# A change to a kernel

A Trainium2 kernel in raw Bass. Each change is traced through the code before it is run; then its result is given, and at the end why.

## The inputs

From the reference program:

~~~python
kernel_name = 'mk_gnn_resnorm_d4_gnn_r64_39b743'
~~~

The reference program's inputs, by name, type and shape:

~~~text
x: float32 [50000, 128]
src: int32 [25000]
dst: int32 [25000]
edge_weight: float32 [25000]
edge_weight1: float32 [25000, 1]
L0_gnn_W_edge: float32 [257, 128]
L0_gnn_b_edge: float32 [128]
L0_gnn_W_node: float32 [256, 128]
L0_gnn_b_node: float32 [128]
L1_gnn_q_w0: float32 [128, 128]
L1_gnn_q_b0: float32 [128]
L1_gnn_k_w0: float32 [128, 128]
L1_gnn_k_b0: float32 [128]
L1_gnn_v_w0: float32 [128, 128]
L1_gnn_v_b0: float32 [128]
L1_gnn_s_w0: float32 [128, 128]
L1_gnn_s_b0: float32 [128]
L1_gnn_q_w1: float32 [128, 128]
L1_gnn_q_b1: float32 [128]
L1_gnn_k_w1: float32 [128, 128]
L1_gnn_k_b1: float32 [128]
L1_gnn_v_w1: float32 [128, 128]
L1_gnn_v_b1: float32 [128]
L1_gnn_s_w1: float32 [128, 128]
L1_gnn_s_b1: float32 [128]
L2_gnn_W_l: float32 [128, 128]
L2_gnn_b_l: float32 [128]
L2_gnn_W_r: float32 [128, 128]
L2_gnn_b_r: float32 [128]
L2_gnn_W_e: float32 [1, 128]
L2_gnn_att: float32 [4, 32]
L2_gnn_bias: float32 [128]
L2_gnn_ln_w: float32 [128]
L2_gnn_ln_b: float32 [128]
L3_gnn_W: float32 [128, 128]
~~~

## The kernel

This version passes the check below. Parts that the changes do not touch are left out, as marked.

~~~python
from contextlib import ExitStack
import concourse.bass as bass
from concourse import mybir
from concourse.alu_op_type import AluOpType as ALU
F32 = mybir.dt.float32
BF16 = mybir.dt.bfloat16
I32 = mybir.dt.int32
U8 = mybir.dt.uint8
ACT = mybir.ActivationFunctionType
AX_X = mybir.AxisListType.X
P = 128
NODES, EDGES = 50000, 25000
TILE = 512
STEPS = 49
EDGE_ROWS = STEPS * TILE
NODE_ROWS = 2 * STEPS * TILE
TABLE_ROWS = NODE_ROWS + EDGE_ROWS
COLS = EDGE_ROWS // P
HALF = COLS // 2
# ... lines 20 to 24 left out
ROW_SLOTS, EARLY_TILES = 3, 12
class Tile:
    def __init__(self, i, c):
        self.i, self.c = i, c
        self.n = ROUND * i + c
        self.slot = self.at(2)
        self.half = self.turn(2)
    def at(self, slots):
        return self.c % slots
    def turn(self, slots):
        return ROUND // slots * self.i + (self.c - self.c % slots) // slots
class Step:
    def __init__(self, i, c):
        self.i, self.c = i, c
    def tile(self, lag):
        t = Tile(self.i, self.c - lag)
        return None if isinstance(t.n, int) and not 0 <= t.n < STEPS else t
    def group(self, lag):
        g = Tile(self.i, self.c - lag)
        if isinstance(g.n, int) and not 0 <= g.n <= STEPS:
            return None, 0, 0
        return g, (0 if self.tile(lag) else 2), (3 if self.tile(lag + 1) else 2)
def run_steps(eng, lag, step):
    for c in range(ROUND):
        step(Step(0, c))
    with eng.Fori(1, STEPS // ROUND) as i:
        for c in range(ROUND):
            step(Step(i, c))
    for c in range(STEPS - STEPS % ROUND, STEPS + lag):
        step(Step(0, c))
# ... lines 55 to 59 left out
def wait(eng, sem, value):
    if not (isinstance(value, int) and value <= 0):
        eng.wait_ge(sem, value)
def quarters(ap):
    return [ap[:, P * j:P * (j + 1)] for j in range(TILE // P)]
def edge_index(columns, n, j):
    return bass.IndirectOffsetOnAxis(ap=columns[:, 4 * n + j:4 * n + j + 1], axis=0)
def by_row(ap):
    return ap.rearrange("p (j f) -> p j f", f=P)
def edge_rows(table, n):
    return table[bass.ds(NODE_ROWS + n * TILE, TILE), :].rearrange("(j p) f -> p j f", p=P)
# ... lines 71 to 74 left out
def names_of_weights():
    return ["w_src", "w_dst", "w_node", "w_red", "q0", "k0", "v0", "s0", "q1", "k1", "v1", "s1",
            "w_l", "w_r", "w3t", "ident", "center", "heads8", "blocks4"]
# ... lines 78 to 80 left out
def setup(nc, io, h):
    with ExitStack() as ctx:
        ctx.enter_context(nc.cleanup_on_exit())
        sem = lambda name: nc.alloc_semaphore("i_" + name)
        sb = lambda name, shape, dt=F32: ctx.enter_context(nc.sbuf_tensor("i_" + name, shape, dt))
        bank = lambda name: ctx.enter_context(nc.psum_tensor("i_" + name, [P, TILE], F32))
        src_slots, past_slots = 6, 3
        dst_next, same, at_end = (sb(n, [P, COLS], I32) for n in ("dst_next", "same", "at_end"))
        here, prior = sb("here", [HALF, 2 * P], I32), sb("prior", [HALF, 2 * P], I32)
# ... lines 90 to 96 stand in the diff
        blocks = sb("blocks", [HALF, 4, P], BF16)
        block_first = sb("block_first", [HALF, 2])
        place_i, place = sb("place_i", [P, 2], I32), sb("place", [P, 2], BF16)
        per_block = sb("per_block", [HALF, 2], BF16)
# ... lines 101 to 103 left out
        is_found, to_edge = sb("is_found", [P, COLS]), sb("to_edge", [P, COLS])
        rev, rev_before = sb("rev", [HALF, 2 * P], I32), sb("rev_before", [HALF, 2 * P], I32)
        rev_row = sb("rev_row", [HALF, 2 * P], I32)
        goes_on, begins, zeros = (sb(n, [HALF, 2 * P]) for n in ("goes_on", "begins", "zeros"))
        found, unfound, flip = sb("found", [HALF, 2 * P]), sb("unfound", [HALF, 2 * P]), sb("flip", [P, P])
        ends_row, carry, carry_col = sb("ends_row", [1, 2 * COLS]), sb("carry", [1, COLS + 1]), sb("carry_col", [HALF, 2])
# ... lines 110 to 112 left out
        src_landed = [sem(f"src_landed{s}") for s in range(src_slots)]
        (indexed, loaded, numbered, chain, rows_zero, src1_ready, up_ready, masks_ready, masks_stored, conts_landed,
         src1_turned, src1_kept, src1_stored, firsts_ready, up_turned, tables_ready, past_ready, block_ready, hit_ready,
         place_ready, chunks_ready, chunk_ends, carry_ready, carry_cols, whole_ready, rows_turned, rows_kept,
         rows_flipped, sum_ready, mean_ready) = map(sem, (
# ... lines 118 to 166 left out
        def _(dve):
            links = [0]
            def link(ins):
                links[0] += 1
                ins.then_inc(chain, 1)
                dve.wait_ge(chain, links[0])
# ... lines 173 to 177 left out
            nc.vector.memset(last_dst[:, 0:1], 0.0)
# ... lines 179 to 185 left out
            nc.vector.tensor_tensor(goes_here[:, :], here[:, :], prior[:, :], ALU.is_equal).then_inc(masks_ready, 1)
            link(nc.vector.tensor_scalar(dst1[:, :], h.dst_i[:, :], 1.0, None, ALU.add))
            link(nc.vector.tensor_tensor(same[:, :], h.dst_i[:, :], dst_next[:, :], ALU.is_equal))
            dve.wait_ge(src1_turned, 1)
# ... lines 190 to 197 stand in the diff
            nc.vector.tensor_tensor(up_lo[:, :], step_up[:, :], up_hi[:, :], ALU.subtract).then_inc(up_ready, 1)
            link(nc.vector.scalar_tensor_tensor(out=at_end[:, :], in0=same[:, :], scalar=float(1 << 20),
                                                in1=h.dst_i[:, :], op0=ALU.mult, op1=ALU.add))
# ... lines 201 to 203 left out
            link(nc.vector.tensor_tensor(goes_on[:, :], rev[:, :], rev_before[:, :], ALU.is_equal))
            link(nc.vector.tensor_scalar(begins[:, :], goes_on[:, :], -1.0, 1.0, ALU.mult, ALU.add))
# ... lines 206 to 211 left out
            def compare(n):
                dve.wait_ge(src_landed[n % src_slots], 16 * (n // src_slots + 1))
# ... lines 214 to 234 left out
            dve.wait_ge(place_ready, STEPS)
            ends = psw[:, 0:2 * COLS].rearrange("p (c k) -> p k c", k=2)
# ... lines 237 to 277 left out
        def _(pe):
            ident, one = h.w["ident"], ones[0:1, 0:1]
# ... lines 280 to 320 left out
            for k, x in enumerate((found, unfound)):
                for g in range(2):
                    at = COLS * k + HALF * g
# ... lines 324 to 372 left out
def store_group(sp, g, a, b, t, table, xo, out_ready, node_stored, edge_stored):
# ... lines 374 to 378 left out
    if b == 3:
        e = Tile(g.i, g.c - 1)
        sp.dma_start(edge_rows(table, e.n), by_row(xo[:, g.slot, 2, :])).then_inc(edge_stored[e.slot], 16)
def all_stored(sp, node_stored, edge_stored):
    for s in range(2):
        sp.wait_ge(node_stored[s], 16 * tiles_in_slot(s))
        sp.wait_ge(edge_stored[s], 16 * tiles_in_slot(s))
def gather_dst(pool, io, h, k):
    n, j = divmod(k, 4)
    s = n % EARLY_TILES
    pool.indirect_dma_start(out=quarters(h.xd0[:, s, :])[j], out_offset=None, in_=io["x0"],
                            in_offset=edge_index(h.dst_i, n, j)).then_inc(h.xd0_landed[s], 16)
# ... lines 391 to 393 left out
def gather_src(pool, io, h, k):
    n, j = divmod(k, 4)
    s = n % ROW_SLOTS
    pool.indirect_dma_start(out=quarters(h.xs0[:, s, :])[j], out_offset=None, in_=io["x0"],
                            in_offset=edge_index(h.src_i, n, j)).then_inc(h.xs0_landed[s], 16)
def layer0(nc, io, h):
    with ExitStack() as ctx:
        ctx.enter_context(nc.cleanup_on_exit())
        sem = lambda name: nc.alloc_semaphore("e_" + name)
        sb = lambda name, shape, dt=F32: ctx.enter_context(nc.sbuf_tensor(name, shape, dt))
        ps = lambda name, banks: ctx.enter_context(nc.psum_tensor(name, [P, banks, TILE], F32))
# ... lines 405 to 407 left out
        xn, nodeT = sb("xn", [P, 2, 2, TILE]), sb("nodeT", [P, 2, 2, TILE])
# ... lines 409 to 412 left out
        var, lnv, rstd = sb("var", [P, 2, 12]), sb("lnv", [P, 12]), sb("rstd", [P, 2, 12])
        xo, xb = sb("xo", [P, 2, 3, TILE]), sb("xb", [P, 2, 2, TILE])
        psT, psZ, psY, psE = ps("psT", 2), ps("psZ", 1), ps("psY", 3), ps("psE", 2)
        node_landed, erow_landed, node_stored, edge_stored, xb_stored = [
            [sem(f"{n}{s}") for s in range(2)] for n in (
# ... lines 418 to 427 stand in the diff
            def step(t):
                n = t.tile(0).n
                pool.wait_ge(e_turned, n + 1)
                soon = n + ROW_SLOTS
                if soon < STEPS:
                    pool.wait_ge(h.xs0_landed[soon % ROW_SLOTS], 64 * (soon // ROW_SLOTS))
                    for j in range(4):
                        gather_src(pool, io, h, 4 * soon + j)
                for k in range(dst_rows_by(n), dst_rows_by(n + 1)):
                    pool.wait_ge(h.xd0_landed[k // 4 % EARLY_TILES], 64 * (k // 4 // EARLY_TILES))
                    gather_dst(pool, io, h, k)
            run_written_out(0, step)
# ... lines 440 to 445 stand in the diff
                    s = now.slot
                    wait(sp, n_turned, now.n - 1)
                    sp.dma_start(xn[:, s, :, :], node_rows(x0, now.n)).then_inc(node_landed[s], 16)
                    wait(sp, z_ready, now.n - 1)
                    sp.dma_start(erow[0:1, s, :], io["ew"][:, bass.ds(now.n * TILE, TILE)]).then_inc(erow_landed[s], 16)
                store_group(sp, g, a, b, t, x1, xo, out_ready, node_stored, edge_stored)
                if g and a == 0:
                    sp.wait_ge(xb_ready, g.n + 1)
# ... lines 454 to 459 stand in the diff
        def _(pe):
            def turned(dst, src):
                for o, x in zip(quarters(dst), quarters(src)):
                    ins = nc.tensor.transpose(o, x, h.w["ident"][:, :])
                return ins
            def centred(dst, src):
                for o, x in zip(quarters(dst), quarters(src)):
                    ins = nc.tensor.matmul(o, x, h.w["center"][:, :], start=True, stop=True)
                return ins
            def turn_edges(e):
                sd, ss = e.at(EARLY_TILES), e.at(ROW_SLOTS)
# ... lines 471 to 474 left out
                turned(psT[:, 1, :], h.xs0[:, ss, :]).then_inc(e_turned, 1)
            def step(t):
                soon, now, last, old = t.tile(-1), t.tile(0), t.tile(1), t.tile(2)
                if now:
# ... lines 479 to 482 left out
                    pe.wait_ge(node_landed[now.slot], 16 * (now.half + 1))
# ... lines 484 to 486 left out
                    pe.wait_ge(erow_landed[now.slot], 16 * (now.half + 1))
                    wait(pe, ce_ready, now.n - 2)
# ... lines 489 to 521 left out
        def _(act):
            nc.scalar.preload_act_table_set(LN_EXP)
            def keep_edges(e):
                act.wait_ge(e_turned, e.n + 1)
                wait(act, te_ready, e.n - edge_slots + 1)
                nc.scalar.activation(edgeT[:, e.at(edge_slots), :, :], psT[:, :, :], ACT.Copy).then_inc(e_kept, 1)
            def step(t):
                soon, now, last, old = t.tile(-1), t.tile(0), t.tile(1), t.tile(2)
# ... lines 530 to 571 left out
        def _(dve):
            nc.vector.memset(erow[:, :, :], 0.0).then_inc(erow_zero, 1)
            def step(t):
# ... lines 575 to 587 left out
                if old:
                    wait(dve, ee_ready, old.n)
                    nc.vector.tensor_tensor(tT[:, 2, :], lr[:, 2, :], edgeT[:, old.at(edge_slots), 0, :],
                                            ALU.add).then_inc(te_ready, 1)
                if now:
# ... lines 593 to 599 left out
                    first = 0.0 if isinstance(now.n, int) and now.n == 0 else red[:, 1 - s, TILE - 1:TILE]
                    nc.vector.tensor_tensor_scan(red[:, s, :], h.cont[:, bass.ds(now.n * TILE, TILE)], msg[:, :],
                                                 first, ALU.mult, ALU.add).then_inc(red_ready, 1)
                if g2:
                    norm_sum(nc, dve, g2, a2, b2, sq, var, sq_ready, var_ready, rstd_ready)
                if g3:
                    dve.wait_ge(rstd_ready, g3.n + 1)
                    e = Tile(g3.i, g3.c - 1)
                    if a3 == 0:
# ... lines 609 to 614 stand in the diff
                                            by_row(cen[:, g3.at(cen_slots), a3:b3, :].rearrange("p b n -> p (b n)")),
                                            scale, ALU.mult).then_inc(out_ready, 1)
                    if a3 == 0:
                        dve.wait_ge(out_ready, g3.n + 1)
                        wait(dve, xb_stored[g3.slot], 16 * g3.half)
                        wide = lambda x: by_row(x.rearrange("p b n -> p (b n)"))
                        nc.vector.tensor_tensor(wide(xb[:, g3.slot, :, :]), wide(xo[:, g3.slot, 0:2, :]),
                                                h.s_b1c[:, :].rearrange("p (o f) -> p o f", o=1).to_broadcast([P, 8, P]),
                                                ALU.add).then_inc(xb_ready, 1)
            run_steps(dve, 4, step)
def gather_pair(nc, pool, h, now, table, xs, xd, src_landed, dst_landed, turned, per_step):
    s = now.slot
    wait(pool, src_landed[s], 64 * now.half)
    wait(pool, dst_landed[s], 64 * now.half)
    wait(pool, turned, per_step * (now.n - 2) + 2)
    for rows, columns, landed in ((xs, h.src_row, src_landed), (xd, h.dst_row, dst_landed)):
# ... lines 631 to 636 stand in the diff
        tag = f"c{layer}_"
        sem = lambda name: nc.alloc_semaphore(tag + name)
        sb = lambda name, shape, dt=F32: ctx.enter_context(nc.sbuf_tensor(tag + name, shape, dt))
        bank = lambda name: ctx.enter_context(nc.psum_tensor(tag + name, [P, TILE], F32))
        table, result = (io["x1"], io["h1"]) if layer == 0 else (io["h1"], io["x2"])
        w_q, w_k, w_v = (h.w[f"{k}{layer}"] for k in "qkv")
        w_s = h.w["s0"] if layer == 0 else h.s1c
# ... lines 644 to 651 stand in the diff
        drop, dropm, c, u, p = (sb(n, [P, TILE]) for n in ("drop", "dropm", "c", "u", "p"))
        pv, den, num = sb("pv", [P, TILE]), sb("den", [P, 2, TILE]), sb("num", [P, 2, TILE])
        lnd, rden, agg = (sb(n, [P, TILE]) for n in ("lnd", "rden", "agg"))
        pre, xo = sb("pre", [P, 2, 3, TILE]), sb("xo", [P, 2, 3, TILE])
        xe = None if layer else sb("xe", [P, 2, TILE])
        x1r = sb("x1r", [P, 2, 3, TILE]) if layer else None
        sq = sb("sq", [P, 3, TILE]) if layer else None
        var, lnv, rstd = sb("var", [P, 2, 12]), sb("lnv", [P, 12]), sb("rstd", [P, 2, 12])
        psT = [bank(f"psT{k}") for k in range(2)]
        psQ, psV, psA = bank("psQ"), bank("psV"), bank("psA")
        psE = [bank(f"psE{k}") for k in range(3)]
        far_landed, src_landed, dst_landed, node_landed, x1n_landed, x1e_landed, node_stored, edge_stored = [
# ... lines 664 to 673 stand in the diff
             "pren_ready", "pree_ready", "sq_ready", "var_ready", "lnv_ready", "rstd_ready", "out_ready"))
# ... lines 675 to 691 stand in the diff
                        wait(sp, m_ready, now.n - 1)
                        sp.dma_start(h.far[:, here], io["far"][:, here].to_broadcast([P, TILE])
                                     ).then_inc(far_landed[s], 16)
                if layer:
                    u0 = t.group(0)[0]
                    if u0:
                        wait(sp, pren_ready, 2 * u0.n - 2)
                        sp.sem_inc(starts_sp, 1)
                        wait(sp, pree_ready, u0.n - 2)
# ... lines 701 to 703 left out
                    if last:
                        sp.dma_start(by_row(x1r[:, u0.slot, 2, :]),
                                     edge_rows(io["x1"], last.n)).then_inc(x1e_landed[last.slot], 16)
                if layer:
                    store_group(sp, g, a, b, t, result, xo, out_ready, node_stored, edge_stored)
                    return
# ... lines 710 to 716 stand in the diff
            run_steps(sp, 3, step)
            all_stored(sp, node_stored, edge_stored)
        @block.tensor
        def _(pe):
            def turn(k, now, rows, landed, count):
                pe.wait_ge(landed, count)
                wait(pe, turned_sb, 4 * now.n + k - 1)
# ... lines 724 to 735 stand in the diff
                    s = now.slot
                    turn(0, now, xs[:, s, :], src_landed[s], 64 * (now.half + 1))
                    turn(1, now, xd[:, s, :], dst_landed[s], 64 * (now.half + 1))
                    pe.wait_ge(turned_sb, 4 * now.n + 2)
                    wait(pe, kq_ready, now.n)
                    nc.tensor.matmul(psQ[:, :], w_q[:, :], xdT[:, s, :], start=True, stop=True).then_inc(q_ready, 1)
                    turn(2, now, xn[:, s, 0, :], node_landed[s], 16 * (now.half + 1))
# ... lines 743 to 766 stand in the diff
            def keep_q(now):
# ... lines 768 to 773 stand in the diff
                for j in range(max(first, 4 * a), min(end, 4 * b)):
                    ins = nc.scalar.activation(quarters(xo[:, g.slot, j // 4, :])[j % 4],
                                               quarters(pre[:, g.slot, j // 4, :])[j % 4], ACT.Copy,
# ... lines 777 to 784 stand in the diff
                        if k == 0:
                            wait(act, v_ready, now.n - 1)
                        else:
                            wait(act, ee_ready, now.n - 1)
                        nc.scalar.activation(dst, psT[k][:, :], ACT.Copy).then_inc(turned_sb, 1)
                if layer and g:
                    if a == 0:
                        act.wait_ge(pren_ready, 2 * g.n + 2)
                    if b == 3:
# ... lines 794 to 800 stand in the diff
                    wait(act, num_ready, last.n)
                    nc.scalar.activation(c[:, :], dropm[:, :], ACT.Exp).then_inc(c_ready, 1)
                    act.wait_ge(u_ready, last.n + 1)
# ... lines 804 to 820 stand in the diff
                        scale_rows(t, g, a, b, 0, 3)
                if last:
                    act.wait_ge(den_ready, last.n + 1)
# ... lines 824 to 826 left out
                    wait(act, agg_ready, last.n)
                    nc.scalar.activation(rden[:, :], lnd[:, :], ACT.Exp, scale=-1.0).then_inc(rden_ready, 1)
                if layer and g:
                    scale_rows(t, g, a, b, 3, 12).then_inc(out_ready, 1)
                if now and not layer:
# ... lines 832 to 841 stand in the diff
                    dve.wait_ge(en_ready, 2 * now.n + 1 + k)
                    dve.wait_ge(x1n_landed[now.slot], 16 * (now.half + 1))
                else:
                    dve.wait_ge(ee_ready, old.n + 1)
                    dve.wait_ge(x1e_landed[old.slot], 16 * (old.half + 1))
                nc.vector.tensor_tensor(pre[:, g.slot, k, :], psE[k][:, :], x1r[:, g.slot, k, :],
                                        ALU.add).then_inc(pren_ready if k < 2 else pree_ready, 1)
            def step(t):
                now, last, (g, a, b) = t.tile(0), t.tile(1), t.group(1)
                if last:
                    s = last.slot
                    dve.wait_ge(a_ready, last.n + 1)
                    dve.wait_ge(carry_ready, last.n + 1)
                    here = bass.ds(last.n * TILE, TILE)
                    if not layer:
                        dve.wait_ge(far_landed[s], 16 * (last.half + 1))
                    nc.vector.tensor_tensor_scan(m[:, s, 1:TILE + 1], h.far[:, here], psA[:, :], m[:, s, 0:1],
                                                 ALU.add, ALU.max).then_inc(m_ready, 1)
                if layer and b == 3:
                    add_x1(t, g, 2)
                if last:
                    dve.wait_ge(m_ready, last.n + 1)
# ... lines 864 to 867 left out
                    nc.vector.tensor_tensor(u[:, :], psA[:, :], m[:, s, 1:TILE + 1], ALU.subtract).then_inc(u_ready, 1)
                    dve.wait_ge(drop_ready, last.n + 1)
                    wait(dve, c_ready, last.n)
                    nc.vector.scalar_tensor_tensor(out=dropm[:, :], in0=drop[:, :], scalar=0.0, in1=h.far[:, here],
# ... lines 872 to 877 stand in the diff
                    dve.wait_ge(p_ready, last.n + 1)
                    wait(dve, num_ready, last.n)
                    nc.vector.scalar_tensor_tensor(out=pv[:, :], in0=psV[:, :], scalar=b_v, in1=p[:, :],
                                                   op0=ALU.add, op1=ALU.mult).then_inc(pv_ready, 1)
                    first = isinstance(last.n, int) and last.n == 0
# ... lines 883 to 888 left out
                    dve.wait_ge(pv_ready, last.n + 1)
                    wait(dve, agg_ready, last.n - 1)
# ... lines 891 to 894 left out
                if now:
                    dve.wait_ge(k_ready, now.n + 1)
                    dve.wait_ge(q_sb, now.n + 1)
                    wait(dve, a_ready, now.n)
                    nc.vector.scalar_tensor_tensor(out=kq[:, :], in0=psQ[:, :], scalar=b_k, in1=q[:, :],
                                                   op0=ALU.add, op1=ALU.mult).then_inc(kq_ready, 1)
                if last:
                    dve.wait_ge(rden_ready, last.n + 1)
                    dve.wait_ge(num_ready, last.n + 1)
                    wait(dve, ee_ready, last.n)
                    nc.vector.tensor_tensor(agg[:, :], num[:, last.slot, :], rden[:, :], ALU.mult).then_inc(agg_ready, 1)
                if now and not layer:
                    wait(dve, out_ready, now.n - 1)
# ... lines 908 to 921 left out
def layer2(nc, io, h):
    with ExitStack() as ctx:
        ctx.enter_context(nc.cleanup_on_exit())
        sem = lambda name: nc.alloc_semaphore("g_" + name)
        sb = lambda name, shape, dt=F32: ctx.enter_context(nc.sbuf_tensor("g_" + name, shape, dt))
        ps = lambda name, banks: ctx.enter_context(nc.psum_tensor("g_" + name, [P, banks, TILE], F32))
        table = io["x2"]
        lag, ring, runs = 11, 12, 7
        heads, chunks, chunk = 4, 32, 112
        ends = lag + STEPS + 3
# ... lines 932 to 936 left out
        xn, x2e = sb("xn", [P, 4, 2, TILE]), sb("x2e", [P, 4, TILE])
        erow = sb("erow", [P, 2, TILE])
        att_a, att_s = sb("att_a", [P, 36]), sb("att_s", [P, 36])
        values = sb("values", [P, ring, 2, TILE])
        low, zl, zsl = sb("low", [P, 2, TILE]), sb("zl", [P, TILE]), sb("zsl", [P, TILE])
        alike = sb("alike", [36, 2, TILE])
        share = sb("share", [P, 2, 3, TILE])
        agg = sb("agg", [P, 2, TILE])
# ... lines 945 to 962 left out
        psT, psP, psZ, psU, psA = ps("psT", 2), ps("psP", 2), ps("psZ", 2), ps("psU", 1), ps("psA", 1)
        src_landed, dst_landed, erow_landed, alike_stored, share_landed = [[sem(f"{n}{s}") for s in range(2)] for n in (
            "src_landed", "dst_landed", "erow_landed", "alike_stored", "share_landed")]
        node_landed, x2e_landed = [[sem(f"{n}{s}") for s in range(4)] for n in ("node_landed", "x2e_landed")]
# ... lines 967 to 988 left out
        def _(pool):
            def step(t):
# ... lines 991 to 995 left out
                for k, columns, landed in ((0, h.dst_row, dst_landed), (1, h.src_row, src_landed)):
                    for j in range(4):
                        pool.indirect_dma_start(out=quarters(xd_xs[:, s, k, :])[j], out_offset=None, in_=table,
                                                in_offset=edge_index(columns, now.n, j)).then_inc(landed[s], 16)
# ... lines 1000 to 1057 left out
                    ins = nc.tensor.transpose(o, x, h.w["ident"][:, :])
# ... lines 1059 to 1070 left out
                    ins = nc.tensor.matmul(dst[0:1, P * k:P * (k + 1)], column, h.w["ident"][:, :], start=True, stop=True)
# ... lines 1072 to 1170 left out
        def _(act):
            nc.scalar.preload_act_table_set(LN_EXP)
            def keep_edges(n):
                act.wait_ge(e_turned, n + 1)
                wait(act, zs_ready, n - 1)
                nc.scalar.activation(edgeT[:, n % 2, :, :], psT[:, :, :], ACT.Copy).then_inc(e_kept, 1)
# ... lines 1177 to 1258 left out
            def link(ins):
                links[0] += 1
                ins.then_inc(chain, 1)
                dve.wait_ge(chain, links[0])
# ... lines 1263 to 1431 left out
def layer3(nc, io, h):
    with ExitStack() as ctx:
        ctx.enter_context(nc.cleanup_on_exit())
        sem = lambda name: nc.alloc_semaphore("f_" + name)
        sb = lambda name, shape, dt=F32: ctx.enter_context(nc.sbuf_tensor("f_" + name, shape, dt))
        bank = lambda name: ctx.enter_context(nc.psum_tensor("f_" + name, [P, TILE], F32))
        table = io["x3"]
        in_slots, out_slots, out_lag = 6, 3, 5
        xs, x3r = sb("xs", [P, in_slots, TILE]), sb("x3r", [P, in_slots, TILE])
# ... lines 1441 to 1443 left out
        var, lnv, rstd = sb("var", [P, 4]), sb("lnv", [P, 4]), sb("rstd", [P, 4])
        xo = sb("xo", [P, out_slots, TILE])
        psT, psY, psE = ([bank(f"{n}{k}") for k in range(2)] for n in ("psT", "psY", "psE"))
        src_landed, x3_landed, cont_landed = [[sem(f"{n}{s}") for s in range(in_slots)] for n in (
# ... lines 1448 to 1455 left out
        def _(pool):
            def step(t):
                now, old = t.tile(0), t.tile(out_lag)
                if now:
# ... lines 1460 to 1462 left out
                    for j in range(4):
                        pool.indirect_dma_start(out=quarters(xs[:, s, :])[j], out_offset=None, in_=table,
                                                in_offset=edge_index(h.src_row, now.n, j)).then_inc(src_landed[s], 16)
                if old:
# ... lines 1467 to 1469 left out
                    for j in range(4):
                        pool.indirect_dma_start(out=io["out"], out_offset=edge_index(h.end_i, old.n, j),
                                                in_=quarters(xo[:, s, :])[j],
                                                in_offset=None, bounds_check=NODE_ROWS - 1,
# ... lines 1474 to 1478 left out
        def _(sp):
            def step(t):
# ... lines 1481 to 1489 left out
        def _(pe):
            def step(t):
# ... lines 1492 to 1508 left out
                        ins = nc.tensor.transpose(o, x, h.w["ident"][:, :])
# ... lines 1510 to 1512 left out
        def _(act):
            nc.scalar.preload_act_table_set(LN_EXP)
            def step(t):
# ... lines 1516 to 1534 left out
        def _(dve):
            def step(t):
# ... lines 1537 to 1549 left out
                if oldest:
                    s = oldest.at(out_slots)
                    dve.wait_ge(rstd_ready, oldest.n + 1)
                    wait(dve, scattered[s], 64 * oldest.turn(out_slots))
                    scale = rstd[:, :].rearrange("p (b o) -> p b o", o=1).to_broadcast([P, 4, P])
                    nc.vector.tensor_tensor(by_row(xo[:, s, :]), by_row(pre[:, oldest.slot, :]), scale,
                                            ALU.mult).then_inc(out_ready, 1)
                if now:
                    s = now.at(in_slots)
                    dve.wait_ge(turned, now.n + 1)
                    dve.wait_ge(cont_landed[s], 16 * (now.turn(in_slots) + 1))
# ... lines 1561 to 1566 left out
def build(nc, io):
    with ExitStack() as ctx:
        sb = lambda name, shape, dt=F32: ctx.enter_context(nc.sbuf_tensor(name, shape, dt))
# ... lines 1570 to 1575 left out
        per_edge = lambda name: sb(name, [P, COLS], I32)
# ... lines 1577 to 1579 left out
        h.b_vs = sb("b_vs", [P, 2])
        h.x01b_node, h.x01b_edge = column("x01b_node"), column("x01b_edge")
        h.blr, h.x2blr, h.bl_out = column("blr"), column("x2blr"), column("bl_out")
        h.b_self, h.x2b_self = column("b_self"), column("x2b_self")
# ... lines 1584 to 1591 stand in the diff
                early.enter_context(nc.cleanup_on_exit())
                h.xd0 = early.enter_context(nc.sbuf_tensor("xd0", [P, EARLY_TILES, TILE], F32))
                h.xs0 = early.enter_context(nc.sbuf_tensor("xs0", [P, ROW_SLOTS, TILE], F32))
                h.xd0_landed = [nc.alloc_semaphore(f"xd0_landed{s}") for s in range(EARLY_TILES)]
                h.xs0_landed = [nc.alloc_semaphore(f"xs0_landed{s}") for s in range(ROW_SLOTS)]
# ... lines 1597 to 1649 left out
def program(nc, shapes, kinds=None):
    io = {n: nc.dram_tensor(f"in_{n}", s, t, kind="ExternalInput").ap() for n, (s, t) in shapes.items()}
    for name in ("x1", "h1", "x2", "x3"):
        io[name] = nc.dram_tensor(f"table_{name}", (TABLE_ROWS, P), F32, kind=kinds or "Internal").ap()
    io["far"] = nc.dram_tensor("far_row", (1, EDGE_ROWS), BF16, kind="Internal").ap()
    io["row_of"] = nc.dram_tensor("row_of", (NODE_ROWS, 1), I32, kind=kinds or "Internal").ap()
    io["out"] = nc.dram_tensor("out", (NODE_ROWS, P), F32, kind="ExternalOutput").ap()
# ... lines 1657 to 1665 left out
~~~

## The check

Each version is built for the chip and then run in the instruction-level simulator with its race detector on. The run must end, and the outputs must be finite and agree with the reference within bounds. A version can fail by a data race, a semaphore race, a deadlock, NaN or inf, wrong values, a read of memory that it has not written, or a refusal by the build. The simulator fills memory that was never written with NaN and refuses most reads of bytes that still belong to an earlier tile.

## Change 1, to the kernel above

~~~diff
--- before.py
+++ after.py
@@ -90,7 +90,7 @@
         goes_here, far_here = sb("goes_here", [HALF, 2 * P], U8), sb("far_here", [HALF, 2 * P], BF16)
         ew1, ewsum = sb("ew1", [P, COLS]), sb("ewsum", [P, 1])
         ones, rowm = sb("ones", [P, P]), sb("rowm", [P, 2])
-        fresh, dst1 = sb("fresh", [P, COLS]), sb("dst1", [P, COLS])
+        dst1 = sb("dst1", [P, COLS])
         src1, src1_rows = sb("src1", [P, COLS]), sb("src1_rows", [HALF, 2 * P])
         last_dst, step_up = sb("last_dst", [P, COLS + 1]), sb("step_up", [P, COLS])
         up_hi, up_hi_i, up_lo = sb("up_hi", [P, COLS]), sb("up_hi_i", [P, COLS], I32), sb("up_lo", [P, COLS])
@@ -190,8 +190,8 @@
             nc.vector.tensor_copy(src1_rows[:, :], psb[0][0:HALF, 0:2 * P]).then_inc(src1_kept, 1)
             dve.wait_ge(masks_ready, 1)
             nc.vector.tensor_scalar(far_here[:, :], goes_here[:, :], -1.0, FAR, ALU.add, ALU.mult).then_inc(masks_ready, 1)
-            link(nc.vector.tensor_scalar(fresh[:, :], same[:, :], -1.0, 1.0, ALU.mult, ALU.add))
-            link(nc.vector.tensor_tensor(last_dst[:, 1:COLS + 1], dst1[:, :], fresh[:, :], ALU.mult))
+            link(nc.vector.tensor_scalar(h.ends[:, :], same[:, :], -1.0, 1.0, ALU.mult, ALU.add))
+            link(nc.vector.tensor_tensor(last_dst[:, 1:COLS + 1], dst1[:, :], h.ends[:, :], ALU.mult))
             link(nc.vector.tensor_tensor(step_up[:, :], last_dst[:, 1:COLS + 1], last_dst[:, 0:COLS], ALU.subtract))
             link(nc.vector.tensor_scalar(up_hi_i[:, :], step_up[:, :], 1.0 / 256, None, ALU.mult))
             link(nc.vector.tensor_scalar(up_hi[:, :], up_hi_i[:, :], 256.0, None, ALU.mult))
@@ -418,10 +418,11 @@
                 "node_landed", "erow_landed", "node_stored", "edge_stored", "xb_stored")]
         (e_turned, n_turned, e_kept, n_kept, erow_zero, z_ready, z01_ready, msg_ready, red_ready, yn_ready, ye_ready,
          y01_ready, lr_ready, te_ready, tn_ready, ee_ready, en_ready, ce_ready, cn_ready, sq_ready, var_ready,
-         lnv_ready, rstd_ready, out_ready, xb_ready) = map(sem, (
+         lnv_ready, rstd_ready, out_ready, xb_ready, masked, last_landed) = map(sem, (
              "e_turned", "n_turned", "e_kept", "n_kept", "erow_zero", "z_ready", "z01_ready", "msg_ready", "red_ready",
              "yn_ready", "ye_ready", "y01_ready", "lr_ready", "te_ready", "tn_ready", "ee_ready", "en_ready",
-             "ce_ready", "cn_ready", "sq_ready", "var_ready", "lnv_ready", "rstd_ready", "out_ready", "xb_ready"))
+             "ce_ready", "cn_ready", "sq_ready", "var_ready", "lnv_ready", "rstd_ready", "out_ready", "xb_ready", "masked",
+             "last_landed"))
         block = ctx.enter_context(nc.Block())
         @block.gpsimd
         def _(pool):
@@ -440,6 +441,9 @@
         @block.sync
         def _(sp):
             sp.wait_ge(erow_zero, 1)
+            sp.dma_start(h.last_flat, h.dst_row[P - 1:P, :]).then_inc(last_landed, 16)
+            sp.wait_ge(last_landed, 16)
+            sp.dma_start(h.last_row[:, :], h.last_flat.rearrange("o (n j) -> (o n) j", j=4)).then_inc(last_landed, 16)
             def step(t):
                 now, (g, a, b) = t.tile(0), t.group(4)
                 if now:
@@ -454,6 +458,7 @@
                     sp.dma_start(node_rows(io["x1b"], g.n), xb[:, g.slot, :, :]).then_inc(xb_stored[g.slot], 16)
             run_steps(sp, 5, step)
             all_stored(sp, node_stored, edge_stored)
+            sp.wait_ge(last_landed, 32)
             for s in range(2):
                 sp.wait_ge(xb_stored[s], 16 * tiles_in_slot(s))
         @block.tensor
@@ -609,6 +614,10 @@
                         wait(dve, node_stored[g3.slot], 16 * g3.half)
                     if b3 == 3:
                         wait(dve, edge_stored[e.slot], 16 * e.half)
+                    if b3 == 3:
+                        nc.vector.tensor_tensor(rstd[:, g3.slot, 8:12], rstd[:, g3.slot, 8:12],
+                                                h.ends[:, bass.ds(4 * e.n, 4)], ALU.mult).then_inc(masked, 1)
+                        dve.wait_ge(masked, e.n + 1)
                     scale = rstd[:, g3.slot, 4 * a3:4 * b3].rearrange("p (b o) -> p b o", o=1).to_broadcast(
                         [P, 4 * (b3 - a3), P])
                     nc.vector.tensor_tensor(by_row(xo[:, g3.slot, a3:b3, :].rearrange("p b n -> p (b n)")),
@@ -631,6 +640,13 @@
         for j in range(4):
             pool.indirect_dma_start(out=quarters(rows[:, s, :])[j], out_offset=None, in_=table,
                                     in_offset=edge_index(columns, now.n, j)).then_inc(landed[s], 16)
+def gather_rows(nc, pool, h, now, table, xs, src_landed, turned):
+    s = now.slot
+    wait(pool, src_landed[s], 64 * now.half)
+    wait(pool, turned, 3 * (now.n - 2) + 1)
+    for j in range(4):
+        pool.indirect_dma_start(out=quarters(xs[:, s, :])[j], out_offset=None, in_=table,
+                                in_offset=edge_index(h.src_row, now.n, j)).then_inc(src_landed[s], 16)
 def conv(nc, io, h, layer):
     with ExitStack() as ctx:
         ctx.enter_context(nc.cleanup_on_exit())
@@ -644,8 +660,13 @@
         to_rows = h.w["ident"] if layer == 0 else h.w["center"]
         s_bias = h.s_b0 if layer == 0 else h.s_b1c
         b_q, b_k, b_v = h.col(f"q_b{layer}"), h.col(f"k_b{layer}"), h.b_vs[:, layer:layer + 1]
-        xs, xd = sb("xs", [P, 2, TILE]), sb("xd", [P, 2, TILE])
-        xsT, xdT = sb("xsT", [P, 2, TILE]), sb("xdT", [P, 2, TILE])
+        spread = not layer
+        d_slots = 3 if spread else 2
+        per_tile = 3 if spread else 4
+        xs, xd = sb("xs", [P, 2, TILE]), sb("xd", [P, d_slots, TILE])
+        xsT, xdT = sb("xsT", [P, 2, TILE]), sb("xdT", [P, d_slots, TILE])
+        goes_on = sb("goes_on", [P, d_slots, TILE], U8) if spread else None
+        last_rows, last_T = (sb("last_rows", [STEPS, P]), sb("last_T", [P, STEPS])) if spread else (None, None)
         xn, xnT = sb("xn", [P, 2, 2, TILE]), sb("xnT", [P, 2, 2, TILE])
         q, kq = sb("q", [P, TILE]), sb("kq", [P, TILE])
         m = sb("m", [P, 2, TILE + 1])
@@ -664,10 +685,12 @@
             [sem(f"{n}{s}") for s in range(2)] for n in
             ("far_landed", "src_landed", "dst_landed", "node_landed", "x1n_landed", "x1e_landed", "node_stored",
              "edge_stored")]
-        (starts_sp, turned, turned_sb, q_ready, q_sb, k_ready, v_ready, kq_ready, a_ready, carry_ready, m_ready,
+        d_landed, on_landed = ([sem(f"{n}{s}") for s in range(d_slots)] for n in ("d_landed", "on_landed"))
+        (last_landed, last_turned, last_kept, d_turned, d_filled, starts_sp, turned, turned_sb, q_ready, q_sb, k_ready, v_ready, kq_ready, a_ready, carry_ready, m_ready,
          drop_ready, dropm_ready, c_ready, u_ready, p_ready, pv_ready, den_ready, num_ready, lnd_ready, rden_ready,
          agg_ready, en_ready, ee_ready, oute_ready, pren_ready, pree_ready, sq_ready, var_ready, lnv_ready, rstd_ready,
          out_ready) = map(sem, (
+             "last_landed", "last_turned", "last_kept", "d_turned", "d_filled",
              "starts_sp", "turned", "turned_sb", "q_ready", "q_sb", "k_ready", "v_ready", "kq_ready", "a_ready",
              "carry_ready", "m_ready", "drop_ready", "dropm_ready", "c_ready", "u_ready", "p_ready", "pv_ready",
              "den_ready", "num_ready", "lnd_ready", "rden_ready", "agg_ready", "en_ready", "ee_ready", "oute_ready",
@@ -675,17 +698,35 @@
         block = ctx.enter_context(nc.Block())
         @block.gpsimd
         def _(pool):
+            if spread:
+                pool.indirect_dma_start(out=last_rows[:, :], out_offset=None, in_=table,
+                                        in_offset=bass.IndirectOffsetOnAxis(ap=h.last_row[:, 3:4], axis=0)
+                                        ).then_inc(last_landed, 16)
             def step(t):
                 now = t.tile(0)
-                gather_pair(nc, pool, h, now, table, xs, xd, src_landed, dst_landed, turned, 4)
+                if spread:
+                    gather_rows(nc, pool, h, now, table, xs, src_landed, turned)
+                else:
+                    gather_pair(nc, pool, h, now, table, xs, xd, src_landed, dst_landed, turned, 4)
             run_written_out(0, step)
         @block.sync
         def _(sp):
+            def load_dst(e):
+                s, here = e.at(d_slots), bass.ds(e.n * TILE + 1, TILE - 1)
+                wait(sp, d_filled, e.n - d_slots + 1)
+                sp.dma_start(by_row(xd[:, s, :]), edge_rows(table, e.n)).then_inc(d_landed[s], 16)
+                sp.dma_start(goes_on[:, s, 0:TILE - 1], h.cont_flat[:, here].to_broadcast([P, TILE - 1])
+                             ).then_inc(on_landed[s], 16)
             def step(t):
                 now, last, (g, a, b) = t.tile(0), t.tile(1), t.group(2)
+                soon = t.tile(-1)
+                if spread and now and isinstance(now.n, int) and now.n == 0:
+                    load_dst(now)
+                if spread and now and soon:
+                    load_dst(soon)
                 if now:
                     s = now.slot
-                    wait(sp, turned, 4 * now.n - 4)
+                    wait(sp, turned, per_tile * (now.n - 1))
                     sp.dma_start(xn[:, s, :, :], node_rows(table, now.n)).then_inc(node_landed[s], 16)
                     if not layer:
                         here = bass.ds(now.n * TILE, TILE)
@@ -710,7 +751,7 @@
                 if last:
                     sp.wait_ge(out_ready, last.n + 1)
                     sp.dma_start(node_rows(result, last.n), xo[:, last.slot, 0:2, :]).then_inc(node_stored[last.slot], 16)
-                old = t.tile(3)
+                old = t.tile(2)
                 if old:
                     sp.wait_ge(oute_ready, old.n + 1)
                     sp.dma_start(edge_rows(result, old.n), by_row(xe[:, old.slot, :])).then_inc(edge_stored[old.slot], 16)
@@ -724,12 +765,67 @@
                 for o, x in zip(quarters(psT[k % 2]), quarters(rows)):
                     ins = nc.tensor.transpose(o, x, h.w["ident"][:, :])
                 ins.then_inc(turned, 1)
+            def turn_spread(k, now, rows, landed, count):
+                pe.wait_ge(landed, count)
+                wait(pe, turned_sb, 3 * now.n + k)
+                for o, x in zip(quarters(psT[0]), quarters(rows)):
+                    ins = nc.tensor.transpose(o, x, h.w["ident"][:, :])
+                ins.then_inc(turned, 1)
+            def turn_dst(e):
+                s = e.at(d_slots)
+                pe.wait_ge(d_landed[s], 16 * (e.turn(d_slots) + 1))
+                wait(pe, d_filled, e.n)
+                for o, x in zip(quarters(psT[1]), quarters(xd[:, s, :])):
+                    ins = nc.tensor.transpose(o, x, h.w["ident"][:, :])
+                ins.then_inc(d_turned, 1)
             def own_rows(now, k):
-                pe.wait_ge(turned_sb, 4 * now.n + 3 + k)
+                pe.wait_ge(turned_sb, per_tile * (now.n + 1) - 1 + k)
                 wait(pe, pren_ready, 2 * now.n - 1 + k)
                 for o, x in zip(quarters(psE[k]), quarters(xnT[:, now.slot, k, :])):
                     ins = nc.tensor.matmul(o, x, w_s[:, :], start=True, stop=True)
                 ins.then_inc(en_ready, 1)
+            def edge_products(last):
+                pe.wait_ge(agg_ready, last.n + 1)
+                wait(pe, pree_ready if layer else oute_ready, last.n)
+                for o, x, y in zip(quarters(psE[2]), quarters(agg), quarters(xdT[:, last.at(d_slots), :])):
+                    nc.tensor.matmul(o, x, to_rows[:, :], start=True, stop=False)
+                    ins = nc.tensor.matmul(o, y, w_s[:, :], start=False, stop=True)
+                ins.then_inc(ee_ready, 1)
+            def values(now):
+                wait(pe, pv_ready, now.n)
+                nc.tensor.matmul(psV[:, :], w_v[:, :], xsT[:, now.slot, :], start=True, stop=True).then_inc(v_ready, 1)
+            def alike(now):
+                pe.wait_ge(kq_ready, now.n + 1)
+                wait(pe, u_ready, now.n)
+                nc.tensor.matmul(psA[:, :], h.w["heads8"][:, :], kq[:, :], start=True, stop=True).then_inc(a_ready, 1)
+            def step_spread(t):
+                now, last, soon = t.tile(0), t.tile(1), t.tile(-1)
+                if now:
+                    s = now.slot
+                    if isinstance(now.n, int) and now.n == 0:
+                        pe.wait_ge(last_landed, 16)
+                        nc.tensor.transpose(psA[:, 0:STEPS], last_rows[:, :], h.w["ident"][0:STEPS, 0:STEPS]
+                                            ).then_inc(last_turned, 1)
+                        turn_dst(now)
+                        pe.wait_ge(last_kept, 1)
+                    turn_spread(0, now, xs[:, s, :], src_landed[s], 64 * (now.half + 1))
+                if last:
+                    edge_products(last)
+                if now:
+                    pe.wait_ge(d_filled, now.n + 1)
+                    wait(pe, kq_ready, now.n)
+                    nc.tensor.matmul(psQ[:, :], w_q[:, :], xdT[:, now.at(d_slots), :],
+                                     start=True, stop=True).then_inc(q_ready, 1)
+                    turn_spread(1, now, xn[:, s, 0, :], node_landed[s], 16 * (now.half + 1))
+                    pe.wait_ge(q_sb, now.n + 1)
+                    nc.tensor.matmul(psQ[:, :], w_k[:, :], xsT[:, s, :], start=True, stop=True).then_inc(k_ready, 1)
+                    turn_spread(2, now, xn[:, s, 1, :], node_landed[s], 16 * (now.half + 1))
+                    own_rows(now, 0)
+                    values(now)
+                    own_rows(now, 1)
+                    alike(now)
+                    if soon:
+                        turn_dst(soon)
             def step(t):
                 now, last = t.tile(0), t.tile(1)
                 if now:
@@ -743,24 +839,13 @@
                     turn(3, now, xn[:, s, 1, :], node_landed[s], 16 * (now.half + 1))
                     pe.wait_ge(q_sb, now.n + 1)
                     nc.tensor.matmul(psQ[:, :], w_k[:, :], xsT[:, s, :], start=True, stop=True).then_inc(k_ready, 1)
-                    wait(pe, pv_ready, now.n)
-                    nc.tensor.matmul(psV[:, :], w_v[:, :], xsT[:, s, :], start=True, stop=True).then_inc(v_ready, 1)
+                    values(now)
                     own_rows(now, 0)
-                    if layer:
-                        own_rows(now, 1)
-                    pe.wait_ge(kq_ready, now.n + 1)
-                    wait(pe, u_ready, now.n)
-                    nc.tensor.matmul(psA[:, :], h.w["heads8"][:, :], kq[:, :], start=True, stop=True).then_inc(a_ready, 1)
-                    if not layer:
-                        own_rows(now, 1)
+                    own_rows(now, 1)
+                    alike(now)
                 if last:
-                    pe.wait_ge(agg_ready, last.n + 1)
-                    wait(pe, pree_ready if layer else oute_ready, last.n)
-                    for o, x, y in zip(quarters(psE[2]), quarters(agg), quarters(xdT[:, last.slot, :])):
-                        nc.tensor.matmul(o, x, to_rows[:, :], start=True, stop=False)
-                        ins = nc.tensor.matmul(o, y, w_s[:, :], start=False, stop=True)
-                    ins.then_inc(ee_ready, 1)
-            run_steps(pe, 1, step)
+                    edge_products(last)
+            run_steps(pe, 1, step_spread if spread else step)
         @block.scalar
         def _(act):
             nc.scalar.preload_act_table_set(LN_EXP)
@@ -768,6 +853,10 @@
                 act.wait_ge(q_ready, now.n + 1)
                 wait(act, kq_ready, now.n)
                 nc.scalar.activation(q[:, :], psQ[:, :], ACT.Identity, bias=b_q).then_inc(q_sb, 1)
+            def keep_edges(last):
+                act.wait_ge(ee_ready, last.n + 1)
+                wait(act, edge_stored[last.slot], 16 * last.half)
+                nc.scalar.activation(xe[:, last.slot, :], psE[2][:, :], ACT.Relu).then_inc(oute_ready, 1)
             def scale_rows(t, g, a, b, first, end):
                 act.wait_ge(rstd_ready, g.n + 1)
                 free_of_stores(act, t, g, a, b, node_stored, edge_stored)
@@ -777,8 +866,13 @@
                                                scale=rstd[:, g.slot, j:j + 1])
                 return ins
             def step(t):
-                now, last, old, (g, a, b) = t.tile(0), t.tile(1), t.tile(2), t.group(1)
-                if now:
+                now, last, (g, a, b) = t.tile(0), t.tile(1), t.group(1)
+                if now and spread:
+                    s = now.slot
+                    act.wait_ge(turned, 3 * now.n + 1)
+                    wait(act, v_ready, now.n - 1)
+                    nc.scalar.activation(xsT[:, s, :], psT[0][:, :], ACT.Copy).then_inc(turned_sb, 1)
+                elif now:
                     s = now.slot
                     for k, dst in enumerate((xsT[:, s, :], xdT[:, s, :])):
                         act.wait_ge(turned, 4 * now.n + k + 1)
@@ -794,7 +888,9 @@
                         act.wait_ge(pree_ready, g.n)
                     wait(act, var_ready, g.n)
                     nc.scalar.activation(sq[:, a:b, :], pre[:, g.slot, a:b, :], ACT.Square).then_inc(sq_ready, 1)
-                if layer and now:
+                if now:
+                    if spread and last:
+                        keep_edges(last)
                     keep_q(now)
                 if last:
                     act.wait_ge(dropm_ready, last.n + 1)
@@ -804,17 +900,14 @@
                     wait(act, pv_ready, last.n)
                     wait(act, den_ready, last.n)
                     nc.scalar.activation(p[:, :], u[:, :], ACT.Exp).then_inc(p_ready, 1)
-                if old and not layer:
-                    act.wait_ge(ee_ready, old.n + 1)
-                    wait(act, edge_stored[old.slot], 16 * old.half)
-                    nc.scalar.activation(xe[:, old.slot, :], psE[2][:, :], ACT.Relu).then_inc(oute_ready, 1)
-                if now:
-                    if not layer:
-                        keep_q(now)
+                if spread and last and not now:
+                    keep_edges(last)
+                if now:
                     for k in range(2):
-                        act.wait_ge(turned, 4 * now.n + k + 3)
+                        act.wait_ge(turned, per_tile * (now.n + 1) - 1 + k)
                         wait(act, en_ready, 2 * now.n - 3 + k)
-                        nc.scalar.activation(xnT[:, s, k, :], psT[k][:, :], ACT.Copy).then_inc(turned_sb, 1)
+                        nc.scalar.activation(xnT[:, s, k, :], psT[0 if spread else k][:, :],
+                                             ACT.Copy).then_inc(turned_sb, 1)
                 if layer and g:
                     norm_scale(nc, act, h, g, a, b, var, lnv, rstd, var_ready, lnv_ready, rstd_ready, out_ready)
                     if a == 0:
@@ -832,10 +925,23 @@
                     act.wait_ge(pren_ready, 2 * now.n + 2)
                     wait(act, node_stored[s], 16 * now.half)
                     nc.scalar.activation(xo[:, s, 0:2, :], pre[:, s, 0:2, :], ACT.Relu).then_inc(out_ready, 1)
-            run_steps(act, 2, step)
+            run_steps(act, 2 if layer else 1, step)
         @block.vector
         def _(dve):
             nc.vector.memset(m[:, 0, 0:1], 0.0).then_inc(carry_ready, 1)
+            def fill_dst(e):
+                s, at_last = e.at(d_slots), last_T[:, bass.ds(e.n, 1)]
+                dve.wait_ge(d_turned, e.n + 1)
+                dve.wait_ge(on_landed[s], 16 * (e.turn(d_slots) + 1))
+                wait(dve, ee_ready, e.n - d_slots + 1)
+                nc.vector.tensor_copy(xdT[:, s, TILE - 1:TILE], at_last)
+                nc.vector.tensor_tensor_scan(xdT[:, s, TILE - 2::-1], goes_on[:, s, TILE - 2::-1],
+                                             psT[1][:, TILE - 2::-1], at_last, ALU.mult, ALU.add).then_inc(d_filled, 1)
+            if spread:
+                dve.wait_ge(last_turned, 1)
+                nc.vector.tensor_copy(last_T[:, :], psA[:, 0:STEPS]).then_inc(last_kept, 1)
+                dve.wait_ge(last_kept, 1)
+                fill_dst(Tile(0, 0))
             def add_x1(t, g, k):
                 now, old = t.tile(0), t.tile(2)
                 if k < 2:
@@ -872,6 +978,9 @@
                                                    op0=ALU.min, op1=ALU.add).then_inc(dropm_ready, 1)
                     wait(dve, drop_ready, last.n)
                     nc.vector.tensor_copy(m[:, 1 - s, 0:1], m[:, s, TILE:TILE + 1]).then_inc(carry_ready, 1)
+                soon = t.tile(-1)
+                if spread and now and soon:
+                    fill_dst(soon)
                 if layer and g:
                     norm_sum(nc, dve, g, a, b, sq, var, sq_ready, var_ready, rstd_ready)
                 if last:
@@ -1584,8 +1693,10 @@
         h.eps, h.eps4, h.den_eps = column("eps"), column("eps4"), column("den_eps")
         h.src_i, h.dst_i, h.end_i = per_edge("src_i"), per_edge("dst_i"), per_edge("end_i")
         h.src_row, h.dst_row = per_edge("src_row"), per_edge("dst_row")
+        h.ends, h.last_row = sb("ends", [P, COLS]), sb("last_row", [STEPS, 4], I32)
         io["x1b"] = nc.dram_tensor("table_x1b", (NODE_ROWS, P), F32, kind="Internal").ap()
         h.src1_flat = nc.dram_tensor("src1_flat", (1, EDGE_ROWS), F32, kind="Internal").ap()
+        h.last_flat = nc.dram_tensor("last_flat", (1, COLS), I32, kind="Internal").ap()
         h.cont_flat = nc.dram_tensor("cont_flat", (1, EDGE_ROWS), U8, kind="Internal").ap()
         with nc.sbuf_tensor("cont", [P, EDGE_ROWS], U8) as h.cont:
             with ExitStack() as early:
~~~

### Trace

1. The hunks, in order.
 - Setup: `fresh` is dropped and `h.ends` ([P, COLS] F32) takes its place.
 - layer0: new semaphores `masked` and `last_landed`. SP copies `h.dst_row[P-1:P, :]` to DRAM `h.last_flat`, then to `h.last_row` [49, 4], and waits for 32 at the end. DVE multiplies `rstd[:, slot, 8:12]` by `h.ends`.
 - New helper `gather_rows`.
 - conv: `spread` (layer 0 only), `d_slots` 3, `per_tile` 3, buffers `goes_on`, `last_rows`, `last_T`, a third slot of `xd`/`xdT`, semaphores `d_landed`, `on_landed`, `last_landed`, `last_turned`, `last_kept`, `d_turned`, `d_filled`.
 - conv Pool: one gather of last rows, then only `xs` per tile. conv SP: `load_dst`; `old` is now tile(2).
 - conv PE: `turn_spread` through psT[0], `turn_dst` through psT[1], `step_spread`; layer 1's `own_rows(1)` keeps its place before `alike`, and its `values` moves ahead of `own_rows(0)` by name only.
 - conv ACT: one `xsT` copy per spread tile, `keep_edges` moved a step earlier, lag 1 for layer 0.
 - conv DVE: prologue with `last_T` and `fill_dst(Tile(0, 0))`, then `fill_dst(soon)` inside `step`.
 - build: `h.ends`, `h.last_row`, `h.last_flat`.

2. Setup. `link(nc.vector.tensor_scalar(h.ends[:, :], same[:, :], -1.0, 1.0, ALU.mult, ALU.add))` is followed by its chain wait before the product reads it. The values are those `fresh` had. Any unseen use of `fresh` lies in omitted lines.

3. Last rows. `last_flat` element c is edge 128c + 127. After the split with j=4, `last_row[n, 3]` is column 4n+3, edge 512n + 511. Does the second DMA read before the first has landed? `sp.wait_ge(last_landed, 16)` stands between; a full 16 means all data landed, as the Trainium skill's page "DMA: Bandwidth & Descriptors" says. The final wait is 32. Where `dst_row` is written is in omitted lines.

4. Mask in layer0. For e.n = 0 the group is 1, `b3 == 3`, one increment, wait 1. For e.n = 48 the wait is 49, with 49 increments. The in-place product is thus complete before the broadcast read of `rstd`. VectorE alone would not make that read safe, and the wait supplies the order. Columns 4·48 to 195 fit 196.

5. Meaning of the fill. Masked edge rows are 0 except at a run's end. `goes_on[t]` is `cont_flat` at t+1, count 511. The backward scan gives `goes_on[t]*x[t+1] + psT[t]` from t = 510 to 0, with x[511] = `at_last`. That copies the end row back over its run. The `at_last` operand is fp32 [P, 1], and `last_T` is fenced by `dve.wait_ge(last_kept, 1)`.

6. SP `load_dst(e)` waits `d_filled >= e.n - 2`. For e = 3 that is 1: tile 0 is filled, so slot 0 of `xd` and `goes_on` has been read. e = 48 waits 46, so tile 45 is filled. Each slot has one transfer in flight; `turn_dst` waits 16·(turn+1). The slots close.

7. psT[0] in `turn_spread`: k = 0, 1, 2 wait 3n + k copies out. Tile 0 waits 0, 1, 2; tile 10 waits 30, 31, 32. ACT waits `turned` 3n+1, then `per_tile*(n+1) - 1 + k` = 3n+2, 3n+3. These counts agree. SP's reload of `xn` waits 3(n-1), meaning tile n-2 is fully turned. `gather_rows` waits 3(n-2)+1, the `xs` turn of tile n-2, also right.

8. PE and psA in the prologue: the transpose of `last_rows` [49, P] goes to `psA[:, 0:49]`; `pe.wait_ge(last_kept, 1)` comes before the later `alike` write. The identity slice is 49 by 49, and input and output are both fp32. `turn_dst(0)` precedes that wait, so DVE's `fill_dst(Tile(0, 0))` gets `d_turned` = 1 and gives `d_filled` = 1.

9. Now the step-0 order on PE. After the prologue: turn xs(0); `pe.wait_ge(d_filled, 1)`, met; Q(0); turn xn; `q_sb` 1; K(0); turn xn second half; `own_rows(0)`; `values`; `own_rows(1)`; `alike(now)`; only then `if soon: turn_dst(soon)`. `alike` holds `pe.wait_ge(kq_ready, now.n + 1)`, which is `kq_ready >= 1` at tile 0. So `d_turned` goes to 2 only after `kq_ready` is 1.

10. The step-0 order on DVE. `last` is None, so the first blocks are skipped. Next stands `soon = t.tile(-1)`, `if spread and now and soon: fill_dst(soon)`, with e.n = 1. Its first wait is `dve.wait_ge(d_turned, e.n + 1)`, which is `d_turned >= 2`. The kq product, `scalar_tensor_tensor(out=kq[:, :], ...).then_inc(kq_ready, 1)`, is in the later `if now:` block of the same step. It sits after this wait on the same engine, whose queue is strict FIFO.

11. Can anything else break the circle? `d_turned` is incremented only in `turn_dst`, called for tile 0 and then after `alike`. `kq_ready` has its printed increment after the fill, and it needs `k_ready` from K(0). The DVE prologue fills only tile 0 and issues no kq. Neither `run_steps` nor `Fori` reorders, since step 0 is a plain Python trip. PE waits for kq(0), which stands behind a DVE wait for `turn_dst(1)`, which stands behind PE's wait. The circle closes with two engines and no dependence on timing.

12. Could step 9's position be misread? The hunk places `fill_dst(soon)` after the `m[:, 1 - s, 0:1]` copy and before `norm_sum`; the kq block is printed after the `pv_ready`, `num` part. The PE hunk ends with `alike(now)` and then `turn_dst(soon)`. The order stands.

13. Remaining places. `keep_edges(last)` waits `ee_ready` n, given by `edge_products(last)`, which PE issues before Q(n). `oute_ready >= last.n` is met by the previous step's ACT work. SP `old` as tile(2) comes after ACT's step. In `fill_dst`, `ee_ready >= e.n - 2` frees the `xdT` slot of tile e-3. PSUM use stays at 8 banks. The conv layer-0 growth of about 6.3 KiB is below what layer 1 adds with `x1r` (12 KiB) and `sq` (6 KiB) over `xe` (4 KiB). The persistent growth is about 0.8 KiB; the total that it adds to cannot be summed from the printed lines.

14. Weighing. layer0's additions appear ordered and their values right. The certain fault comes in the first step of the layer-0 conv: DVE at `d_turned >= 2`, PE at `kq_ready >= 1`, on every schedule. The remaining doubt is a builder refusal of the negative-step slices, which nothing printed supports. The forecast is a deadlock.

Verdict before the run: it deadlocks (chance of passing: 3 in 100).

### Result

The version deadlocked.

~~~text
DeadlockException: Deadlock detected!
simulate(): machine quiescent with 12 timeline(s) still parked — deadlock:
  Core 0: PE waits for DVE, DVE waits for PE.
  The program has branches, so an instruction said to be still to come may never run.
  Core 0: PE is stuck at I-7890 (Matmult, kernel.py:800): c0_kq_ready (Sem134) is 0 and must be >= 1. DVE I-9234 (TensorScalarPtr, kernel.py:1008) would add 1, but comes 4 instructions after I-9229, where DVE is stuck; 12 more instructions would add to it.
  Core 0: DVE is stuck at I-9229 (EventSemaphore, just before kernel.py:937): c0_d_turned (Sem125) is 1 and must be >= 2. PE I-7896 (Matmult, kernel.py:779) would add 1, but comes 5 instructions after I-7890, where PE is stuck; 11 more instructions would add to it.
  Core 0: PL is stuck at I-6863 (RegisterMove, just before kernel.py:648): c0_turned (Sem128) is 3 and must be >= 4. PE I-7902 (Matmult, kernel.py:772) would add 1, but comes 10 instructions after I-7890, where PE is stuck; 35 more instructions would add to it.
  Core 0: SP is stuck at I-7517 (DMACopy, kernel.py:753): c0_out_ready (Sem158) is 0 and must be >= 1. ACT I-8715 (Activation, kernel.py:927) would 
~~~

## Trying a fix

Steps 9 to 11 found it: PE at `c0_kq_ready` 0, DVE at `c0_d_turned` 1 of 2. Tile 1 closes further circles: `values` needs `pv_ready` behind the fill, `edge_products` needs agg behind kq, `keep_edges` precedes rden. PE's turn must come earlier, the edge work later.

~~~diff
--- before.py
+++ after.py
@@ -810,7 +810,4 @@
                         pe.wait_ge(last_kept, 1)
                     turn_spread(0, now, xs[:, s, :], src_landed[s], 64 * (now.half + 1))
-                if last:
-                    edge_products(last)
-                if now:
                     pe.wait_ge(d_filled, now.n + 1)
                     wait(pe, kq_ready, now.n)
@@ -822,9 +819,11 @@
                     turn_spread(2, now, xn[:, s, 1, :], node_landed[s], 16 * (now.half + 1))
                     own_rows(now, 0)
+                    if soon:
+                        turn_dst(soon)
                     values(now)
                     own_rows(now, 1)
                     alike(now)
-                    if soon:
-                        turn_dst(soon)
+                if last:
+                    edge_products(last)
             def step(t):
                 now, last = t.tile(0), t.tile(1)
@@ -890,6 +889,4 @@
                     nc.scalar.activation(sq[:, a:b, :], pre[:, g.slot, a:b, :], ACT.Square).then_inc(sq_ready, 1)
                 if now:
-                    if spread and last:
-                        keep_edges(last)
                     keep_q(now)
                 if last:
@@ -901,6 +898,4 @@
                     wait(act, den_ready, last.n)
                     nc.scalar.activation(p[:, :], u[:, :], ACT.Exp).then_inc(p_ready, 1)
-                if spread and last and not now:
-                    keep_edges(last)
                 if now:
                     for k in range(2):
@@ -926,4 +921,6 @@
                     wait(act, node_stored[s], 16 * now.half)
                     nc.scalar.activation(xo[:, s, 0:2, :], pre[:, s, 0:2, :], ACT.Relu).then_inc(out_ready, 1)
+                if spread and last:
+                    keep_edges(last)
             run_steps(act, 2 if layer else 1, step)
         @block.vector
~~~

`turn_dst(soon)` now needs only `d_filled >= n + 1` from the step before, so DVE fills and reaches pv and kq. `edge_products` follows `alike`, and ACT keeps that tile after rden, so agg can come first. The three-slot counts and the `oute_ready` counts stay. SP stores tile n - 2 one step later. The remaining risk is a wrong value or a race in later tiles that the deadlock hid, or a left-out wait. Chance of passing: 83 in 100.

The patched version passed the check.

The run confirms the patched order in the simulator, on no chip. It cures the circles. `edge_products` goes back to the end of the step, where it stood before change 1, and `keep_edges` moves to the end of its step but stays a step earlier than before change 1. No hunk was tested alone. The forecast's "needs only `d_filled >= n + 1`" is false: `turn_dst` also waits for `d_landed`. "SP stores tile n - 2 one step later" holds against ACT's `keep_edges` of that tile in step n - 1; the patch leaves SP's `t.tile(2)` alone and does not move the store.

## Why change 1 failed

An increment that stands behind a wait on the same queue cannot come before that wait is met, and if the wait depends on that increment, neither ever comes. In step 0 `alike` waits for `kq_ready` 1 ahead of `turn_dst(soon)`, and `fill_dst(soon)` waits for `d_turned` 2 ahead of the kq product. The rule follows from the code and the message. The Trainium skill's PSUM page calls VectorE's queue strict FIFO and keeps matmuls in issue order, so a chip would hang too (not run).

Before the change, layer 0 had no work for the next tile on PE or DVE: `turn(1, ...)` turned the same tile's `xd`, and kq waited for no fill. `edge_products` stood at the step's end, after `alike`, and ACT stored `t.tile(2)`, whose products PE had issued a step earlier.

The same rule covers the second fault. In step 1 `edge_products(last)` waits for `agg_ready` 1, DVE makes `agg` after kq(1), and kq(1) needs `k_ready` 2, from K(1) behind `edge_products`. ACT's `keep_edges(last)` waits for `ee_ready` 1 ahead of the `p` and `rden` that `agg` needs. No run showed these circles, since step 0 stopped first; they are read from the code.

The trace in hindsight. Steps 9 to 11 decided it. Step 13 has a false number, "about 6.3 KiB": 2048 + 2048 + 1536 + 512 + 196 = 6340 bytes, about 6.2 KiB. Step 13 also clears `keep_edges(last)` and `edge_products(last)` by their counts and misses their order: at step 1 they wait for `ee_ready` 1 and `agg_ready` 1, which depend on later instructions of the same queues. Step 14's "The remaining doubt is a builder refusal" is therefore false, as further circles were open. The first result settles the builder doubt, since the kernel was built and simulated. The patched version moves `turn_dst(soon)` ahead of `values` and `alike`, moves both calls behind what they need and keeps `fill_dst` where the change put it; its pass also bears out the mask and fill values of steps 4 and 5 within the check's bounds. Steps 2 and 3 left parts to omitted lines.

To carry over. When work for the next or last tile is moved within a software-pipelined step, list each engine's waits and increments in issue order for the first two steps, and look for an increment that stands behind a wait depending on it. Continue after the first circle, because a later step may hold another.
